# A change to a kernel

A Trainium2 kernel in Tile for eight cores. Each change is traced through the code before it is run; then its result is given, and at the end why.

## The inputs

From the reference program:

~~~python
kernel_name = 'mk_macaron_d1_jaxref_r8_b2c473'
_drawn_inputs = setup_float32
def setup_float32(seed: int=0):
    np.random.seed(seed)
    _w = jnp.asarray
    def _L0_attn_setup():
        import jax, jax.numpy as jnp
        import numpy as np
        HIDDEN = 512
        HEAD_DIM = 128
        N_Q_HEADS = 32
        N_KV_HEADS = 8
        SLIDING_WINDOW = 128
        ROPE_THETA = 10000.0
        BATCH, SEQ = (1, 256)
        def _rope(t, pos):
            d = t.shape[-1]
            half = d // 2
            inv_freq = ROPE_THETA ** (-jnp.arange(half, dtype=jnp.float32) / half)
            ang = pos[:, None].astype(jnp.float32) * inv_freq[None, :]
            cos = jnp.cos(ang)[None, :, None, :]
            sin = jnp.sin(ang)[None, :, None, :]
            t1, t2 = (t[..., :half], t[..., half:])
            return jnp.concatenate([t1 * cos - t2 * sin, t1 * sin + t2 * cos], axis=-1)
        key = jax.random.key(0)
        ks = jax.random.split(key, 5)
        w_scale = HIDDEN ** (-0.5)
        return {'x': jax.random.normal(ks[0], (BATCH, SEQ, HIDDEN), jnp.float32), 'wq': jax.random.normal(ks[1], (HIDDEN, N_Q_HEADS * HEAD_DIM), jnp.float32) * w_scale, 'wk': jax.random.normal(ks[2], (HIDDEN, N_KV_HEADS * HEAD_DIM), jnp.float32) * w_scale, 'wv': jax.random.normal(ks[3], (HIDDEN, N_KV_HEADS * HEAD_DIM), jnp.float32) * w_scale, 'wo': jax.random.normal(ks[4], (N_Q_HEADS * HEAD_DIM, HIDDEN), jnp.float32) * w_scale}
    _L0_attn_in = _L0_attn_setup()
    def _L0_ffn_setup():
        import jax, jax.numpy as jnp
        import numpy as np
        B, S, D, O, E, R = (2, 512, 512, 512, 8, 16)
        TOP_K = 2
        SCALING = 32.0 / 16.0
        key = jax.random.key(0)
        k = jax.random.split(key, 6)
        x = jax.random.normal(k[0], (B, S, D), dtype=jnp.float32)
        W_base = jax.random.normal(k[1], (O, D), dtype=jnp.float32) * 0.02
        b_base = jax.random.normal(k[2], (O,), dtype=jnp.float32) * 0.02
        W_router = jax.random.normal(k[3], (E, D), dtype=jnp.float32) * 0.01
        lora_A = jax.random.normal(k[4], (E, R, D), dtype=jnp.float32) * (1.0 / np.sqrt(D))
        lora_B = jax.random.normal(k[5], (E, O, R), dtype=jnp.float32) * 0.02
        return {'x': x, 'W_base': W_base, 'b_base': b_base, 'W_router': W_router, 'lora_A': lora_A, 'lora_B': lora_B}
    _L0_ffn_in = _L0_ffn_setup()
    _d = {'L0_attn_x': _L0_attn_in['x'], 'L0_attn_wq': _L0_attn_in['wq'], 'L0_attn_wk': _L0_attn_in['wk'], 'L0_attn_wv': _L0_attn_in['wv'], 'L0_attn_wo': _L0_attn_in['wo'], 'L0_ffn_W_base': _L0_ffn_in['W_base'], 'L0_ffn_b_base': _L0_ffn_in['b_base'], 'L0_ffn_W_router': _L0_ffn_in['W_router'], 'L0_ffn_lora_A': _L0_ffn_in['lora_A'], 'L0_ffn_lora_B': _L0_ffn_in['lora_B']}
    _x0 = _d['L0_attn_x']
    _d['L0_attn_x'] = jax.random.normal(jax.random.fold_in(jax.random.key(0), 1), (4, 256, 512), dtype=_x0.dtype)
    del _x0
    return _d
def setup_float32(seed=0):
    import zlib
    import numpy as np
    out = dict(_drawn_inputs(seed))
    spreads = {}
    factors = {}
    for name, (base, spread) in spreads.items():
        noise = np.random.default_rng([zlib.crc32(name.encode()), seed]).standard_normal(out[name].shape)
        drawn = base * np.exp(spread * noise) if base else spread * noise
        out[name] = jnp.asarray(drawn.astype(out[name].dtype))
    for name, factor in factors.items():
        out[name] = (out[name] * factor).astype(out[name].dtype)
    return out
def setup_inputs():
    return {k: jnp.asarray(v).astype(jnp.bfloat16) for k, v in setup_float32(0).items()}
~~~

## The kernel

This version passes the check below.

~~~python
import numpy as np
from concourse import bass, mybir
from concourse.masks import make_identity
from concourse.libnrt import (
    PhysicalAddress,
    get_dma_mask_from_physical,
    logical_to_physical_core_id,
)
F32 = mybir.dt.float32
BF16 = mybir.dt.bfloat16
U32 = mybir.dt.uint32
U16 = mybir.dt.uint16
ALU = mybir.AluOpType
ACTF = mybir.ActivationFunctionType
AX = mybir.AxisListType
POOL = mybir.EngineType.Pool
D = 512
NH = 16
NG = 4
EPS = 1e-5
NEG = -1.0e30
def input_shard_spec():
    b = ("core_a", "core_b")
    return {
        "L0_attn_x": (b, None, None),
        "L0_attn_wq": (None, "hbm"),
        "L0_attn_wk": (None, "hbm"),
        "L0_attn_wv": (None, "hbm"),
        "L0_attn_wo": ("hbm", None),
    }
def _bf16(a):
    import ml_dtypes
    return np.ascontiguousarray(a).astype(ml_dtypes.bfloat16)
def _tables():
    half = 64
    inv = 10000.0 ** (-np.arange(half, dtype=np.float64) / half)
    ang = np.arange(256, dtype=np.float64)[None, :] * inv[:, None]
    cos = np.concatenate([np.cos(ang), np.cos(ang)], 0)
    sin = np.concatenate([np.sin(ang), -np.sin(ang)], 0)
    sm = 128 ** -0.5
    i = np.arange(128)
    low = i[None, :] <= i[:, None]
    rope = np.concatenate([cos, sin, cos * sm, sin * sm], 1)
    masks = np.concatenate([np.ones((128, 128)), low.T.astype(np.float64), np.where(low, 0.0, NEG)], 1)
    return _bf16(np.concatenate([rope, masks], 1)), (~low).astype(np.uint16)
def _phys(arm, rank):
    base = arm.logical - arm.logical % 8
    return logical_to_physical_core_id(base + rank, arm.node_id_4, trn_type="TRN2")
def _route(arm, src, dst):
    ps, pd = _phys(arm, src), _phys(arm, dst)
    return PhysicalAddress.from_phys(pd), get_dma_mask_from_physical(ps, pd)
def kernel(tc, ins, outs):
    from contextlib import ExitStack
    nc = tc.nc
    x_d = ins["L0_attn_x"]
    wq_d, wk_d, wv_d, wo_d = (ins["L0_attn_" + n] for n in ("wq", "wk", "wv", "wo"))
    wb_d, bb_d, wr_d = ins["L0_ffn_W_base"], ins["L0_ffn_b_base"], ins["L0_ffn_W_router"]
    la_d, lb_d = ins["L0_ffn_lora_A"], ins["L0_ffn_lora_B"]
    out = outs[0]
    tabs, mask_u = _tables()
    tab_t = nc.inline_tensor(tabs, name="rope_and_masks")
    msk_t = nc.inline_tensor(mask_u, name="prev_mask")
    with ExitStack() as st:
        sb = st.enter_context(tc.sbuf_pool(name="sb", bufs=1))
        wk_ = st.enter_context(tc.sbuf_pool(name="work", bufs=2))
        ps = st.enter_context(tc.psum_pool(name="ps", bufs=1))
        def work(shape, dt, tag, bufs=None):
            kw = {} if bufs is None else {"bufs": bufs}
            return wk_.tile(shape, dt, tag=tag, name=tag, **kw)
        def psum(shape, tag, dt=F32):
            return ps.tile(shape, dt, tag=tag, name=tag, bufs={"q": 2, "s": 3, "t": 1, "o": 1, "y": 1}[tag])
        fin = [sb.tile([128, 3, n], BF16, name=f"fin{i}") for i, n in enumerate((D, D // 2, D // 2))]
        rcv = [sb.tile([128, D], BF16, name=f"rcv{t}") for t in range(2)]
        idn = sb.tile([128, 128], BF16, name="idn")
        hot = sb.tile([128, 256], BF16, name="hot")
        nc.vector.memset(hot[:], 0.5)
        make_identity(nc, idn[:])
        for f in fin:
            nc.vector.memset(f[:], 0.0)
        cc = st.enter_context(
            tc.collective(
                replica_groups=[list(range(8))],
                shared_outs=[fin[0][:], fin[1][:], fin[2][:], rcv[0][:], rcv[1][:]],
                sems=5,
            )
        )
        x_sb = sb.tile([128, 2, D], BF16, name="x_sb")
        wb_sb = sb.tile([128, 4, D], BF16, name="wb_sb")
        la_sb = sb.tile([128, D], BF16, name="la_sb")
        wr_sb = sb.tile([8, D], BF16, name="wr_sb")
        bb_bc = sb.tile([128, D], BF16, name="bb_bc")
        lb_sb = sb.tile([128, 4, 8, 16], BF16, name="lb_sb")
        ctab = sb.tile([128, 4 * 256 + 3 * 128], BF16, name="ctab")
        msk = sb.tile([128, 128], U16, name="msk")
        wk_sb = sb.tile([128, 4, D], BF16, name="wk_sb")
        wv_sb = sb.tile([128, 4, D], BF16, name="wv_sb")
        wq_sb = sb.tile([128, 4, 2048], BF16, name="wq_sb")
        wo_sb = sb.tile([128, NH, D], BF16, name="wo_sb")
        def load_wq(q):
            nc.sync.dma_start(
                out=wq_sb[:, :, q * 512 : (q + 1) * 512],
                in_=wq_d[:, q * 512 : (q + 1) * 512].rearrange("(k p) n -> p k n", p=128),
            )
        def load_wo(q):
            nc.sync.dma_start(
                out=wo_sb[:, q * 4 : (q + 1) * 4, :],
                in_=wo_d[q * 512 : (q + 1) * 512, :].rearrange("(h p) n -> p h n", p=128),
            )
        nc.sync.dma_start(out=x_sb[:, 0, :], in_=x_d[0, 0:128, :])
        nc.sync.dma_start(out=la_sb[:], in_=la_d[:, :, :].rearrange("e r d -> (e r) d"))
        nc.sync.dma_start(out=wb_sb[:], in_=wb_d[:, :].rearrange("(c p) d -> p c d", p=128))
        nc.sync.dma_start(out=bb_bc[:], in_=bb_d[:].rearrange("(a o) -> a o", a=1).to_broadcast([128, D]))
        nc.sync.dma_start(out=x_sb[:, 1, :], in_=x_d[0, 128:256, :])
        for c in range(4):
            nc.sync.dma_start(out=lb_sb[:, c], in_=lb_d[:, c * 128 : (c + 1) * 128, :].rearrange("e p r -> p e r"))
        nc.sync.dma_start(out=wk_sb[:], in_=wk_d[:, :].rearrange("(k p) n -> p k n", p=128))
        nc.sync.dma_start(out=ctab[:], in_=tab_t[:, :])
        load_wq(0)
        nc.sync.dma_start(out=wv_sb[:], in_=wv_d[:, :].rearrange("(k p) n -> p k n", p=128))
        load_wq(1)
        load_wq(2)
        load_wo(0)
        nc.sync.dma_start(out=msk[:], in_=msk_t[:, :])
        load_wq(3)
        load_wo(1)
        load_wo(2)
        load_wo(3)
        def bcast(a, n):
            return a.rearrange("p (o s) -> p o s", o=1).to_broadcast([128, n, a.shape[-1]])
        def rope_tab(j, t):
            return ctab[:, j * 256 + t * 128 : j * 256 + (t + 1) * 128]
        ONELOW, ADDM = ctab[:, 1024:1280], ctab[:, 1280:1408]
        IDN = idn[:]
        nc.gpsimd.dma_start(out=wr_sb[:], in_=wr_d[:, :])
        nc.scalar.preload_act_table_set("natural_log_exp_and_others")
        iota = sb.tile([128, 8], F32, name="iota")
        nc.gpsimd.iota(iota[:], [[1, 8]], base=0, channel_multiplier=0, allow_small_or_imprecise_dtypes=True)
        cb = sb.tile([128, 2], F32, name="cb")
        nc.vector.memset(cb[:, 0:1], EPS)
        nc.vector.memset(cb[:, 1:2], 1.0)
        wbT = sb.tile([128, 4, D], BF16, name="wbT")
        aT = sb.tile([128, 4, 136], BF16, name="aT")
        bT = sb.tile([128, D], BF16, name="bT")
        bh = sb.tile([128, D], F32, name="bh")
        na = sb.tile([128, 136], F32, name="na")
        aTc = sb.tile([128, 4, 136], BF16, name="aTc")
        ncw = sb.tile([128, D], F32, name="ncw")
        def keep_warm(n, cols=256, bank="y"):
            pt = psum([128, 512], bank)
            for _ in range(n):
                nc.tensor.matmul(pt[:, 0:cols], hot[:, 0:128], hot[:, 0:cols], start=True, stop=True)
        def stats(src, tag):
            mv = moments(src, tag)
            return mv, rstd(mv, tag)
        def moments(src, tag):
            s6 = work([128, 6], F32, "s6" + tag)
            mv = work([128, 2], F32, "mv" + tag)
            nc.vector.bn_stats(s6[:], src)
            nc.vector.bn_aggr(mv[:], s6[:])
            return mv
        def rstd(mv, tag):
            rs = work([128, 1], F32, "rs" + tag)
            nc.scalar.activation(rs[:], mv[:, 1:2], ACTF.Ln, bias=cb[:, 0:1])
            nc.scalar.activation(rs[:], rs[:], ACTF.Exp, scale=-0.5)
            return rs
        def transpose_z(z, dst, banks, first=0):
            n = 4 // len(banks)
            for b, tag in enumerate(banks):
                pt = psum([128, n, 128], tag, BF16)
                for k in range(n):
                    c = (b * n + k) * 128
                    nc.tensor.transpose(pt[:, k, :], z[:, c : c + 128], IDN)
                (nc.vector.tensor_copy if b != first else nc.scalar.copy)(dst[:, b * n : (b + 1) * n], pt[:])
        class Ffn:
            def __init__(self, xin, xbias, xout, tag, banks, wa=aT):
                self.wa = wa
                self.xin, self.xbias, self.xout, self.tag = xin, xbias, xout, tag
                self.bz, self.bh, self.bt, self.bb = banks
            def stat(self):
                self.moments()
                self.rstd()
            def moments(self):
                self.mv = moments(self.xin, self.tag)
            def rstd(self):
                self.rs = rstd(self.mv, self.tag)
            def center(self):
                self.z = work([128, D], BF16, "z", bufs=3)
                nc.vector.tensor_scalar(self.z[:], self.xin, self.mv[:, 0:1], None, ALU.subtract)
            def norm(self, first=0):
                self.zT = work([128, 4, 128], BF16, "zT")
                transpose_z(self.z, self.zT[:], self.bz, first)
            def turn(self):
                self.zT = work([128, 4, 128], BF16, "zT")
                n = 4 // len(self.bz)
                for b, tag in enumerate(self.bz):
                    pt = psum([128, n, 128], tag, BF16)
                    for k in range(n):
                        c = (b * n + k) * 128
                        nc.tensor.transpose(pt[:, k, :], self.xin[:, c : c + 128], IDN)
                    nc.scalar.copy(self.zT[:, b * n : (b + 1) * n], pt[:])
            def recenter(self):
                mr = work([128, 1], F32, "mr")
                nc.vector.tensor_mul(mr[:], self.mv[:, 0:1], self.rs[:])
                nc.vector.scalar_tensor_tensor(self.xbias, ncw[:], mr[:], self.xbias, ALU.mult, ALU.add)
            def route(self):
                self.ph = ph = psum([128, 136], self.bh)
                for k in range(4):
                    nc.tensor.matmul(ph[:], self.zT[:, k, :], self.wa[:, k, :], start=k == 0, stop=k == 3)
            def top2(self):
                ph = self.ph
                lg = work([128, 8], F32, "lg")
                mx = work([128, 8], F32, "mx")
                mi = work([128, 8], U32, "mi")
                mf = work([128, 2], F32, "mf")
                dl = work([128, 1], F32, "dl")
                w1 = work([128, 1], F32, "w1")
                e2 = work([128, 8], F32, "e2")
                df = work([128, 8], F32, "df")
                we = work([128, 8], F32, "we")
                nc.vector.tensor_copy(lg[:], ph[:, 128:136])
                nc.vector.max(mx[:], lg[:])
                nc.vector.tensor_sub(dl[:], mx[:, 1:2], mx[:, 0:1])
                self.r = lg, mx, mi, mf, w1, e2, df, we
                self.dl = dl
            def soft(self):
                w1 = self.r[4]
                nc.scalar.activation(w1[:], self.dl[:], ACTF.Exp, scale=self.rs[:])
                nc.scalar.activation(w1[:], w1[:], ACTF.Ln, bias=cb[:, 1:2])
                nc.scalar.activation(w1[:], w1[:], ACTF.Exp, scale=-1.0)
            def gate(self, between=None):
                lg, mx, mi, mf, w1, e2, df, we = self.r
                nc.vector.max_index(mi[:], mx[:], lg[:])
                if between:
                    between()
                nc.vector.tensor_copy(mf[:], mi[:, 0:2])
                nc.vector.tensor_scalar(e2[:], iota[:], mf[:, 1:2], None, ALU.is_equal)
                nc.vector.scalar_tensor_tensor(df[:], iota[:], mf[:, 0:1], e2[:], ALU.is_equal, ALU.subtract)
            def gate_pool(self):
                lg, mx, mi, mf, w1, e2, df, we = self.r
                e1 = work([128, 8], F32, "e1")
                nc.vector.max_index(mi[:], mx[:], lg[:])
                nc.gpsimd.tensor_copy(mf[:], mi[:, 0:2])
                nc.gpsimd.tensor_scalar(e2[:], iota[:], mf[:, 1:2], None, ALU.is_equal)
                nc.gpsimd.tensor_scalar(e1[:], iota[:], mf[:, 0:1], None, ALU.is_equal)
                nc.gpsimd.tensor_sub(df[:], e1[:], e2[:])
                nc.gpsimd.tensor_scalar(df[:], df[:], w1[:], None, ALU.mult)
                nc.gpsimd.tensor_add(we[:], df[:], e2[:])
            def weigh(self):
                lg, mx, mi, mf, w1, e2, df, we = self.r
                nc.vector.scalar_tensor_tensor(we[:], df[:], w1[:], e2[:], ALU.mult, ALU.add)
                self.scale_lora()
            def scale_lora(self):
                ph, we = self.ph, self.r[-1]
                self.hw = hw = work([128, 8, 16], BF16, "hw")
                nc.vector.tensor_mul(
                    hw[:],
                    ph[:, 0:128].rearrange("p (e r) -> p e r", e=8),
                    we[:].rearrange("p (e o) -> p e o", o=1).to_broadcast([128, 8, 16]),
                )
            def base(self, ks=range(4)):
                if 0 in ks:
                    self.pb = psum([128, D], self.bb)
                for k in ks:
                    nc.tensor.matmul(self.pb[:], self.zT[:, k, :], wbT[:, k, :], start=k == 0, stop=False)
            def lora(self):
                self.lora_turn()
                self.lora_copy()
            def lora_turn(self):
                self.pt = psum([128, 128], self.bt, BF16)
                nc.tensor.transpose(self.pt[:], self.hw[:].rearrange("p e r -> p (e r)"), IDN)
            def lora_copy(self):
                self.hT = work([128, 128], BF16, "hT")
                nc.scalar.copy(self.hT[:], self.pt[:])
            def base_half(self, i):
                pb = psum([128, 256], "q")
                for k in range(4):
                    nc.tensor.matmul(pb[:], self.zT[:, k, :], wbT[:, k, i * 256 : i * 256 + 256], start=k == 0, stop=False)
                return pb
            def finish_half(self, i, pb):
                cols = slice(i * 256, i * 256 + 256)
                nc.tensor.matmul(pb[:], self.hT[:], bT[:, cols], start=False, stop=True)
                nc.vector.scalar_tensor_tensor(x3h[i][:], pb[:], self.rs[:], self.xbias[:, cols], ALU.mult, ALU.add)
            def finish(self):
                nc.tensor.matmul(self.pb[:], self.hT[:], bT[:], start=False, stop=True)
                nc.vector.scalar_tensor_tensor(self.xout, self.pb[:], self.rs[:], self.xbias, ALU.mult, ALU.add)
        x1 = [sb.tile([128, D], F32, name=f"x1_{t}") for t in range(2)]
        x2 = [sb.tile([128, D], BF16, name=f"x2_{t}") for t in range(2)]
        x3 = [sb.tile([128, D], BF16, name="x3_0"), None]
        xb = [sb.tile([128, D], F32, name=f"xb_{t}") for t in range(2)]
        xc = [sb.tile([128, D], F32, name=f"xc_{t}") for t in range(2)]
        z2T = [sb.tile([128, 4, 128], BF16, name=f"z2T_{t}") for t in range(2)]
        kr = [sb.tile([128, NG, 128], BF16, name=f"kr_{t}") for t in range(2)]
        v0 = sb.tile([128, D], BF16, name="v0")
        dv = sb.tile([128, D], BF16, name="dv")
        n2 = {}
        mv2 = {}
        def stat2(t):
            mv2[t] = moments(x1[t][:], "n")
        def rstd2(t):
            n2[t] = mv2[t], rstd(mv2[t], "n")
        z2 = {}
        def center2(t):
            mv, rs = n2[t]
            z2[t] = work([128, D], BF16, "z", bufs=3)
            nc.vector.tensor_scalar(z2[t][:], x1[t][:], mv[:, 0:1], rs[:], ALU.subtract, ALU.mult)
        def norm2(t, banks):
            transpose_z(z2[t], z2T[t][:], banks)
        class Rope:
            def __init__(self, t, dst, tab):
                self.cos, self.sin = bcast(rope_tab(tab, t), 4), bcast(rope_tab(tab + 1, t), 4)
                self.dst = dst
            def evac(self, pq):
                self.qb = work([128, 4, 128], BF16, "qb", bufs=3)
                nc.scalar.copy(self.qb[:], pq[:])
            def low(self, eng):
                self.rb = work([128, 4, 128], BF16, "rb", bufs=4)
                eng.tensor_mul(self.rb[0:64], self.qb[64:128], self.sin[64:128])
            def high(self, eng):
                eng.tensor_mul(self.rb[64:128], self.qb[0:64], self.sin[0:64])
            def cosine(self):
                self.ra = work([128, 4, 128], BF16, "ra", bufs=4)
                nc.vector.tensor_mul(self.ra[:], self.qb[:], self.cos)
            def add(self):
                nc.vector.tensor_add(self.dst, self.ra[:], self.rb[:])
        def project(pq, w, c0, t, heads):
            for hh in heads:
                c = c0 + hh * 128
                for k in range(4):
                    nc.tensor.matmul(pq[:, hh, :], w[:, k, c : c + 128], z2T[t][:, k, :], start=k == 0, stop=k == 3)
        rk = [Rope(t, kr[t][:], 2) for t in range(2)]
        def K(t, bank):
            pk = psum([128, 4, 128], bank)
            project(pk, wk_sb, 0, t, range(4))
            rk[t].evac(pk)
        def V(t, bank):
            pv = psum([128, D], bank)
            for k in range(4):
                nc.tensor.matmul(pv[:], z2T[t][:, k, :], wv_sb[:, k, :], start=k == 0, stop=k == 3)
            if t == 0:
                nc.scalar.copy(v0[:], pv[:])
            else:
                nc.vector.tensor_sub(dv[:], pv[:], v0[:])
        qr, pq, rq, pn, pT, oT, sc, nm, pe, ls = {}, {}, {}, {}, {}, {}, {}, {}, {}, {}
        def Q(u, half):
            t, g = divmod(u, 4)
            if half == 0:
                pq[u] = psum([128, 4, 128], "q")
            project(pq[u], wq_sb, g * 512, t, range(half * 2, half * 2 + 2))
            if half == 1:
                qr[u] = work([128, 4, 128], BF16, "qr", bufs=4)
                rq[u] = Rope(t, qr[u][:], 0)
                rq[u].evac(pq[u])
        def S(j):
            t, pr = divmod(j, 8)
            g = pr // 2
            u = j // 2
            q = qr[u]
            hs = (pr % 2) * 2
            if t == 0:
                s = psum([128, 2, 128], "s")
                nc.tensor.matmul(s[:], IDN, bcast(ADDM, 2), start=True, stop=False, skip_group_check=True)
                for hh in range(2):
                    nc.tensor.matmul(s[:, hh, :], q[:, hs + hh, :], kr[0][:, g, :], start=False, stop=True, skip_group_check=True)
                sc[j] = s[:]
            else:
                s = psum([128, 2, 256], "s")
                for hh in range(2):
                    for b in range(2):
                        nc.tensor.matmul(s[:, hh, b * 128 : (b + 1) * 128], q[:, hs + hh, :], kr[b][:, g, :], start=True, stop=True)
                sc[j] = s[:, :, 128:256]
                sc[j, 0] = s[:, :, 0:128]
        def M0(j):
            if j >= 8:
                nc.vector.copy_predicated(sc[j], bcast(msk[:], 2), sc[j, 0])
        def M1(j):
            nm[j] = work([128, 2], F32, "nm", bufs=4)
            nc.vector.tensor_reduce(nm[j][:], sc[j], AX.X, ALU.max, negate=True)
        def E(j):
            pe[j] = work([128, 2, 128], BF16, "p", bufs=4)
            ls[j] = work([128, 2], F32, "l", bufs=4)
            for hh in range(2):
                nc.scalar.activation(
                    pe[j][:, hh, :], sc[j][:, hh, :], ACTF.Exp, bias=nm[j][:, hh : hh + 1], accum_out=ls[j][:, hh : hh + 1]
                )
        def N(j):
            if j >= 16:
                return
            ri = work([128, 2], F32, "ri", bufs=4)
            nc.vector.reciprocal(ri[:], ls[j][:])
            pn[j] = work([128, 2, 128], BF16, "pn", bufs=4)
            nc.gpsimd.tensor_mul(pn[j][:], pe[j][:], ri[:].rearrange("p (a o) -> p a o", o=1).to_broadcast([128, 2, 128]))
        def T(j):
            t = j // 8
            pt = psum([128, 2, 128], "q" if j > 8 and j % 2 else "t", BF16)
            for hh in range(2):
                nc.tensor.transpose(pt[:, hh, :], pn[j][:, hh, :], IDN)
            pT[j] = work([128, t + 1, 2, 128], BF16, f"pT{t}", bufs=3)
            if t == 0:
                nc.vector.tensor_copy(pT[j][:, 0], pt[:])
            else:
                nc.vector.tensor_mul(
                    pT[j][:],
                    pt[:].rearrange("p (o h) s -> p o h s", o=1).to_broadcast([128, 2, 2, 128]),
                    ONELOW.rearrange("p (k o s) -> p k o s", k=2, o=1).to_broadcast([128, 2, 2, 128]),
                )
        po = {}
        def PV(j):
            t, pr = divmod(j, 8)
            g = pr // 2
            po[j] = psum([128, 2, 128], "q" if j > 8 and j % 2 else "o")
            nc.tensor.matmul(po[j][:], v0[:, g * 128 : (g + 1) * 128], pT[j][:, 0], start=True, stop=t == 0)
            if t:
                nc.tensor.matmul(po[j][:], dv[:, g * 128 : (g + 1) * 128], pT[j][:, 1], start=False, stop=True)
        def O(j):
            oT[j] = work([128, 2, 128], BF16, "oT", bufs=3)
            nc.scalar.copy(oT[j][:], po[j][:])
        y = {}
        def W(j):
            t, pr = divmod(j, 8)
            if pr == 0:
                y[t] = psum([128, D], "y")
            for hh in range(2):
                h = pr * 2 + hh
                nc.tensor.matmul(y[t][:], oT[j][:, hh, :], wo_sb[:, h, :], start=h == 0, stop=h == NH - 1)
        y_sb = [sb.tile([128, D], BF16, name=f"y_sb{t}") for t in range(2)]
        xy = [sb.tile([128, D], BF16, name=f"xy{t}") for t in range(2)]
        exch_inc = {}
        def send(t):
            nc.scalar.copy(y_sb[t][:], y[t][:])
            for arm in tc.SwitchCoreId([POOL]):
                rank = arm.logical % 8
                pa, mask = _route(arm, rank, rank ^ 1)
                cc.remote_dma(
                    rcv[t][:], y_sb[t][:], remote_sem=cc.sems[t],
                    pid=pa.pnc, routing_id=pa.rid, dma_engine_mask=mask,
                )
            exch_inc[t] = bin(mask).count("1")
        def keep(t):
            (nc.vector if t else nc.gpsimd).tensor_add(xy[t][:], x1[t][:], y_sb[t][:])
        def receive(t):
            cc.wait_inc(cc.sems[t], exch_inc[t], acquire=[rcv[t][:]])
            nc.vector.tensor_add(x2[t][:], xy[t][:], rcv[t][:])
        def with_bias(t):
            nc.gpsimd.tensor_add(xc[t][:], x1[t][:], bh[:])
        def with_own(t):
            nc.gpsimd.tensor_add(xc[t][:], xc[t][:], y_sb[t][:])
        def with_peer(t):
            nc.gpsimd.tensor_add(xc[t][:], xc[t][:], rcv[t][:])
        x3h = [sb.tile([128, 256], BF16, name=f"x3h{i}") for i in range(2)]
        cuts = [
            (x3[0], slice(0, 128), slice(0, D)),
            (x3h[0], slice(128, 256), slice(0, 256)),
            (x3h[1], slice(128, 256), slice(256, 512)),
        ]
        def give(*which):
            for arm in tc.SwitchCoreId([POOL]):
                rank = arm.logical % 8
                if rank >= 2:
                    pa, mask = _route(arm, rank, 0)
                    half = slice(rank % 2 * 64, rank % 2 * 64 + 64)
                    for i in which:
                        cc.remote_dma(
                            fin[i][half, rank // 2 - 1, :], cuts[i][0][half, :], remote_sem=cc.sems[2 + i],
                            pid=pa.pnc, routing_id=pa.rid, dma_engine_mask=mask,
                        )
            for i in which:
                src, rows, cols = cuts[i]
                nc.scalar.dma_start(out=out[0, rows, cols], in_=src[:])
        def take(i):
            src, rows, cols = cuts[i]
            for arm in tc.SwitchCoreId([POOL]):
                rank = arm.logical % 8
                if rank == 0:
                    total = sum(bin(_route(arm, r, 0)[1]).count("1") for r in range(2, 8))
                    cc.wait_inc(cc.sems[2 + i], total, acquire=[fin[i][:]])
            nc.sync.dma_start(out=out[1:4, rows, cols].rearrange("b p d -> p b d"), in_=fin[i][:])
        st.enter_context(tc.manual_schedule())
        pool, dve = nc.gpsimd, nc.vector
        f1 = [
            Ffn(x_sb[:, 0, :], xb[0][:], x1[0][:], "a0", ("t", "s", "t", "q")),
            Ffn(x_sb[:, 1, :], xb[1][:], x1[1][:], "a1", ("o", "s", "o", "y")),
        ]
        f2 = [
            Ffn(x2[0][:], xc[0][:], x3[0][:], "c0", ("s", "s", "s", "q"), aTc),
            Ffn(x2[1][:], xc[1][:], None, "c1", ("st", "s", "o", "q"), aTc),
        ]
        def wb_turn(k, copy):
            pw = psum([128, 4, 128], "s", BF16)
            for c in range(4):
                nc.tensor.transpose(pw[:, c, :], wb_sb[:, c, k * 128 : (k + 1) * 128], IDN)
            src = pw[:].rearrange("p a b -> p (a b)")
            if copy == "dve":
                nc.vector.tensor_scalar(wbT[:, k, :], src, 0.5, None, ALU.mult)
            else:
                nc.scalar.mul(wbT[:, k, :], src, 0.5)
        keep_warm(11)
        f1[0].stat()
        f1[0].center()
        pt = psum([128, 4, 136], "y", BF16)
        for k in range(4):
            nc.tensor.transpose(pt[:, k, 0:128], la_sb[:, k * 128 : (k + 1) * 128], IDN)
        for k in range(4):
            nc.tensor.transpose(pt[:, k, 128:136], wr_sb[:, k * 128 : (k + 1) * 128], IDN[0:8, 0:8])
        nc.scalar.copy(aT[:], pt[:])
        keep_warm(3, 128, "o")
        f1[0].norm(first=1)
        wb_turn(0, "act")
        wb_turn(1, "dve")
        f1[0].route()
        f1[0].top2()
        f1[0].soft()
        f1[0].gate(lambda: wb_turn(2, "dve"))
        wb_turn(3, "act")
        f1[0].base(range(3))
        f1[0].weigh()
        pool.tensor_scalar(bh[:], bb_bc[:], 0.5, None, ALU.mult)
        pool.tensor_add(xb[0][:], x_sb[:, 0, :], bh[:])
        pool.tensor_add(xb[1][:], x_sb[:, 1, :], bh[:])
        pt = psum([128, 4, 128], "o", BF16)
        for c in range(4):
            nc.tensor.transpose(pt[:, c, :], lb_sb[:, c].rearrange("p e r -> p (e r)"), IDN)
        f1[0].base(range(3, 4))
        f1[0].lora_turn()
        nc.scalar.copy(bT[:], pt[:].rearrange("p a b -> p (a b)"))
        f1[0].lora_copy()
        f1[1].stat()
        f1[1].center()
        f1[0].finish()
        f1[1].norm()
        pt = psum([128, 136], "t")
        for k in range(4):
            nc.tensor.matmul(pt[:], hot[:, 0:128], aT[:, k, :], start=k == 0, stop=k == 3)
        nc.scalar.mul(na[:], pt[:], -2.0 / D)
        pool.tensor_add(aTc[:], aT[:], bcast(na[:], 4))
        pcw = psum([128, D], "q")
        for k in range(4):
            nc.tensor.matmul(pcw[:], hot[:, 0:128], wbT[:, k, :], start=k == 0, stop=k == 3)
        f1[1].route()
        f1[1].base()
        stat2(0)
        rstd2(0)
        f1[1].top2()
        center2(0)
        f1[1].soft()
        f1[1].gate()
        norm2(0, "ts")
        nc.scalar.mul(ncw[:], pcw[:], -2.0)
        f1[1].weigh()
        pk = psum([128, 4, 128], "s")
        project(pk, wk_sb, 0, 0, range(2))
        f1[1].lora_turn()
        f1[1].lora_copy()
        project(pk, wk_sb, 0, 0, range(2, 4))
        rk[0].evac(pk)
        f1[1].finish()
        table = {}
        def at(i, slot, *fs):
            table.setdefault((i, slot), []).extend(fs)
        def run(i, slot):
            for f in table.get((i, slot), ()):
                f()
        for u in range(8):
            hi = dve
            at(2 * u - 8, "q", lambda u=u: Q(u, 0))
            at(2 * u - 7, "q", lambda u=u: Q(u, 1))
            at(2 * u - 6, "rope" if u < 6 else "q", lambda u=u: rq[u].low(pool), lambda u=u, hi=hi: rq[u].high(hi), lambda u=u: rq[u].cosine())
            at(2 * u - 5 if u else -6, "rope" if u < 6 else "q", lambda u=u: rq[u].add())
            if u == 0:
                at(-6, "rope", lambda: stat2(1))
        at(-8, "rope", lambda: rk[0].low(pool), lambda: rk[0].high(dve), lambda: rk[0].cosine())
        at(-8, "rope", lambda: rk[0].add())
        at(-5, "x", lambda: V(0, "q"))
        at(-5, "rope", lambda: rstd2(1))
        at(-3, "rope", lambda: center2(1))
        at(-2, "x", lambda: norm2(1, "t"))
        at(-1, "x", lambda: K(1, "y"))
        at(1, "rope", lambda: rk[1].low(pool), lambda: rk[1].high(dve), lambda: rk[1].cosine())
        at(2, "rope", lambda: rk[1].add())
        at(5, "x", lambda: V(1, "q"))
        at(9, "x", lambda: keep(0))
        at(-4, "x", lambda: with_bias(0), lambda: with_bias(1))
        at(13, "q", lambda: with_own(0))
        at(13, "x", lambda: receive(0), lambda: with_peer(0))
        at(14, "x", lambda: f2[0].moments(), lambda: f2[0].turn())
        at(15, "x", lambda: f2[0].route(), lambda: f2[0].top2(), lambda: f2[0].gate())
        def on(f, j):
            if 0 <= j < 16:
                f(j)
        for i in range(-8, 17):
            on(O, i - 1)
            on(E, i + 3)
            on(N, i + 2)
            on(S, i + 4)
            run(i, "q")
            on(M0, i + 4)
            if i < 4:
                on(M1, i + 4)
                run(i, "rope")
                on(T, i + 1)
            else:
                on(T, i + 1)
                on(M1, i + 4)
                run(i, "rope")
            if i < 8:
                on(W, i - 1)
                run(i, "x")
                on(PV, i)
            else:
                on(PV, i)
                on(W, i - 1)
                run(i, "x")
            run(i, "y")
            if i == 8:
                send(0)
        send(1)
        with_own(1)
        f2[0].base()
        f2[0].rstd()
        f2[0].soft()
        f2[0].recenter()
        keep(1)
        f2[0].weigh()
        f2[0].lora()
        f2[0].finish()
        give(0)
        receive(1)
        with_peer(1)
        keep_warm(6, 256, "s")
        f2[1].turn()
        f2[1].moments()
        f2[1].rstd()
        f2[1].route()
        f2[1].top2()
        f2[1].soft()
        f2[1].gate()
        pb = [f2[1].base_half(i) for i in range(2)]
        keep_warm(4, 256, "s")
        f2[1].weigh()
        f2[1].lora()
        f2[1].recenter()
        take(0)
        for i in range(2):
            f2[1].finish_half(i, pb[i])
        give(1, 2)
        take(1)
        take(2)
~~~

## The check

Each version is built for the chip and then run in the instruction-level simulator with its race detector on. The run must end, and the outputs must be finite and agree with the reference within bounds. A version can fail by a data race, a semaphore race, a deadlock, NaN or inf, wrong values, a read of memory that it has not written, or a refusal by the build. The simulator fills memory that was never written with NaN and refuses most reads of bytes that still belong to an earlier tile. Tile gives a tile its slot at its first write; tiles of one tag take their slots in the order in which the code first writes them, while other ready work may be reordered; a deadlock over slots is found when the kernel is built.

## Change 1, to the kernel above

~~~diff
--- before.py
+++ after.py
@@ -189,7 +189,7 @@
             def norm(self, first=0):
                 self.zT = work([128, 4, 128], BF16, "zT")
                 transpose_z(self.z, self.zT[:], self.bz, first)
-            def turn(self):
+            def turn(self, copy):
                 self.zT = work([128, 4, 128], BF16, "zT")
                 n = 4 // len(self.bz)
                 for b, tag in enumerate(self.bz):
@@ -197,11 +197,17 @@
                     for k in range(n):
                         c = (b * n + k) * 128
                         nc.tensor.transpose(pt[:, k, :], self.xin[:, c : c + 128], IDN)
-                    nc.scalar.copy(self.zT[:, b * n : (b + 1) * n], pt[:])
+                    copy(self.zT[:, b * n : (b + 1) * n], pt[:])
             def recenter(self):
                 mr = work([128, 1], F32, "mr")
                 nc.vector.tensor_mul(mr[:], self.mv[:, 0:1], self.rs[:])
                 nc.vector.scalar_tensor_tensor(self.xbias, ncw[:], mr[:], self.xbias, ALU.mult, ALU.add)
+            def recenter_pool(self):
+                mr = work([128, 1], F32, "mr")
+                sh = work([128, D], F32, "sh")
+                nc.gpsimd.tensor_mul(mr[:], self.mv[:, 0:1], self.rs[:])
+                nc.gpsimd.tensor_scalar(sh[:], ncw[:], mr[:], None, ALU.mult)
+                nc.gpsimd.tensor_add(self.xbias, self.xbias, sh[:])
             def route(self):
                 self.ph = ph = psum([128, 136], self.bh)
                 for k in range(4):
@@ -235,10 +241,12 @@
                 nc.vector.tensor_copy(mf[:], mi[:, 0:2])
                 nc.vector.tensor_scalar(e2[:], iota[:], mf[:, 1:2], None, ALU.is_equal)
                 nc.vector.scalar_tensor_tensor(df[:], iota[:], mf[:, 0:1], e2[:], ALU.is_equal, ALU.subtract)
+            def index(self):
+                lg, mx, mi = self.r[:3]
+                nc.vector.max_index(mi[:], mx[:], lg[:])
             def gate_pool(self):
                 lg, mx, mi, mf, w1, e2, df, we = self.r
                 e1 = work([128, 8], F32, "e1")
-                nc.vector.max_index(mi[:], mx[:], lg[:])
                 nc.gpsimd.tensor_copy(mf[:], mi[:, 0:2])
                 nc.gpsimd.tensor_scalar(e2[:], iota[:], mf[:, 1:2], None, ALU.is_equal)
                 nc.gpsimd.tensor_scalar(e1[:], iota[:], mf[:, 0:1], None, ALU.is_equal)
@@ -481,7 +489,7 @@
             Ffn(x_sb[:, 1, :], xb[1][:], x1[1][:], "a1", ("o", "s", "o", "y")),
         ]
         f2 = [
-            Ffn(x2[0][:], xc[0][:], x3[0][:], "c0", ("s", "s", "s", "q"), aTc),
+            Ffn(x2[0][:], xc[0][:], x3[0][:], "c0", ("s", "s", "s", "y"), aTc),
             Ffn(x2[1][:], xc[1][:], None, "c1", ("st", "s", "o", "q"), aTc),
         ]
         def wb_turn(k, copy):
@@ -580,9 +588,10 @@
         at(9, "x", lambda: keep(0))
         at(-4, "x", lambda: with_bias(0), lambda: with_bias(1))
         at(13, "q", lambda: with_own(0))
-        at(13, "x", lambda: receive(0), lambda: with_peer(0))
-        at(14, "x", lambda: f2[0].moments(), lambda: f2[0].turn())
-        at(15, "x", lambda: f2[0].route(), lambda: f2[0].top2(), lambda: f2[0].gate())
+        at(12, "x", lambda: receive(0))
+        at(13, "x", lambda: with_peer(0))
+        at(14, "x", lambda: f2[0].moments())
+        at(16, "x", lambda: f2[0].rstd(), lambda: f2[0].recenter())
         def on(f, j):
             if 0 <= j < 16:
                 f(j)
@@ -614,30 +623,32 @@
                 send(0)
         send(1)
         with_own(1)
+        f2[0].turn(nc.vector.tensor_copy)
+        keep(1)
+        f2[0].route()
+        f2[0].top2()
+        f2[0].index()
+        f2[0].soft()
         f2[0].base()
-        f2[0].rstd()
-        f2[0].soft()
-        f2[0].recenter()
-        keep(1)
-        f2[0].weigh()
-        f2[0].lora()
-        f2[0].finish()
-        give(0)
         receive(1)
         with_peer(1)
-        keep_warm(6, 256, "s")
-        f2[1].turn()
+        f2[0].gate_pool()
+        f2[1].turn(nc.scalar.copy)
         f2[1].moments()
         f2[1].rstd()
+        f2[1].recenter_pool()
         f2[1].route()
         f2[1].top2()
         f2[1].soft()
         f2[1].gate()
         pb = [f2[1].base_half(i) for i in range(2)]
-        keep_warm(4, 256, "s")
+        keep_warm(4, 256, "t")
+        f2[0].scale_lora()
+        f2[0].lora()
         f2[1].weigh()
+        f2[0].finish()
         f2[1].lora()
-        f2[1].recenter()
+        give(0)
         take(0)
         for i in range(2):
             f2[1].finish_half(i, pb[i])
~~~

### Trace

**Step 1. Inventory of the diff, in order.**
- `turn(self, copy)`: the PSUM to `zT` evacuation uses the engine passed in.
- `recenter_pool`: a Pool form of `recenter`; tag `mr` and new tag `sh` ([128, 512] F32, 2 slots).
- `index`: `max_index` leaves `gate_pool`, which keeps tag `e1`, not used before.
- `f2[0]` banks: base accumulator `"q"` becomes `"y"`.
- Table: `receive(0)` moves from 13 to 12. `turn`, `route`, `top2` and `gate` leave slots 14 and 15. `rstd` and `recenter` of `f2[0]` go to slot 16.
- Tail: reordered. `f2[0]` is gated on Pool, `give(0)` follows `receive(1)`, one `keep_warm` is removed and the other uses `"t"`.

**Step 2. `turn`.** Are both callers updated? They are `f2[0].turn(nc.vector.tensor_copy)` and `f2[1].turn(nc.scalar.copy)`, and no table entry still calls `turn`. For `f2[0]`, `bz = "s"`, so n = 4 and the copy is [128,4,128] bf16 from PSUM to SBUF. For `f2[1]`, `bz = "st"`, so n = 2 with two copies into `zT[:, 0:2]` and `zT[:, 2:4]`. The Trainium skill's PSUM page lets both VectorE and ScalarE read any dtype at an element-aligned address. The transposes read `x2[t]`, written by `receive(t)` earlier in the code each time.

**Step 3. Loop table.** Does slot 16 run? `range(-8, 17)` ends at 16, where `W(15)` comes before `run(16, "x")`, so it does. At i = 8 `send(0)` sets `exch_inc[0]`; at 9 `keep(0)` writes `xy[0]`; at 12 `receive(0)` waits on `sems[0]` and writes `x2[0]`. At 13 `with_own(0)` adds `y_sb[0]`, then `with_peer(0)` adds `rcv[0]`, acquired at 12. At 14 `moments` writes `mv`. At 16 `rstd` writes `rs`, and `recenter` reads `mv`, `rs`, `ncw` and `xc[0]`. All of them have writers before that point: `ncw` comes from the prologue, and `xc[0]` from slots -4 and 13. Every input is in place.

**Step 4. Can the earlier wait block the pair?** Pool work after i = 12, such as `N(15)` at 13, can queue behind the wait. The peer's send to this core is at i = 8, before the peer's own `receive(0)` at 12, and it needs nothing from this core's later work. Both sides issue the send first, so no cycle arises.

**Step 5. Bank `"y"`, one slot.** `y[1]` is filled by `W(8)` to `W(15)`; its last matmul is at i = 16 and its reader is `nc.scalar.copy(y_sb[t][:], y[t][:])` in `send(1)`. `f2[0].base()` comes after that. Nothing allocates `"y"` later, because the remaining `keep_warm` names `"t"`. The group starts in `base`, stays open during other matmuls, and stops in `finish`. Could another group's start clear its written bits? The zero region is one bank, and those other groups sit in `q`, `s`, `t`, so the partial sum survives.

**Step 6. Bank `"s"`, three slots.** After `S(15)` the order is the `f2[0]` turn tile, the `f2[0]` `ph`, the first `f2[1]` turn tile, the `f2[1]` `ph`, and the `f2[0]` lora transpose. Taken in rotation they are 0, 1, 2, 0, 1. The fourth needs only the first copy finished. The fifth would need `f2[0].ph` released, whose last reader is `f2[0].scale_lora()`, placed before `f2[0].lora()`. With another free choice, slot 2 is released by the `f2[1]` copy. No allocation awaits a later reader.

**Step 7. Banks `q`, `t`, `o`.** `base_half` takes both `q` slots; their prior holders are T and PV of odd j, ending with j = 15, read by the `pT` write and by `O(15)` at i = 16. `f2[0].base` no longer holds one. Bank `t` holds the second `f2[1]` turn tile and then the `keep_warm` tile, which is never read. Bank `o` receives the `f2[1]` lora transpose after `O(14)`. Nothing collides.

**Step 8. Pool gate.** Is anything read before its writer? `index()` writes `mi` on DVE and `soft()` writes `w1` on ACT using `dl` and `rs`; both precede `gate_pool()`. That computes `e2`, `e1`, `df = e1 - e2`, `df *= w1`, `we = df + e2`, the formula of `gate` plus `weigh`. `scale_lora` takes `self.r[-1]`, which is `we`. Operands are SBUF only, F32 with a U32 source cast in `tensor_copy`, so Pool never touches PSUM. The skill does not list `is_equal` in a Pool `tensor_scalar`; this form is a residual build risk. Pool reading the preceding Pool result uses the same partitions, hence the same core, and Tile also orders it.

**Step 9. `recenter_pool`.** Before it come `with_peer(1)`, `moments` and `rstd` of `f2[1]`. It forms `xc[1] + ncw*mr`, the same value as `recenter`, with F32 SBUF operands. DVE reads `xc[1]` in `finish_half`, later in code, so Tile adds the dependency. `mr` has two slots and its prior user is the slot 16 `recenter`. `sh` adds 4 KiB; the printed persistent tiles are roughly 100 KiB and the work tiles some tens of KiB, well under 208 KiB.

**Step 10. Two FFNs alive at once.** Tags `lg`, `mx`, `mi`, `mf`, `w1`, `e2`, `df`, `we`, `hw`, `hT`, `zT` have two slots. `f2[0]` and `f2[1]` hold one each; the earlier holders are the `f1` pair, long consumed. First writes keep order: Pool writes `mf` for `f2[0]` before `f2[1].gate()` in code, and `f2[0].scale_lora()` writes `hw` before `f2[1].weigh()`. Two live tiles fit two slots.

**Step 11. Queue cycles in the tail.** PE runs the `f2[0]` route and base, the `f2[1]` turn, route and halves, then the `f2[0]` lora transpose, which waits for DVE's `scale_lora`, which waits for Pool's `gate_pool`. Pool's predecessors there are `receive(1)` and `with_peer(1)`, which need only the peer's `send(1)`. DVE's wait in `receive(1)` comes after the `index` on which Pool depends. ACT's `soft` for `f2[0]` precedes its `f2[1]` copies. Every edge points backward in code.

**Step 12. `give(0)` after `receive(1)`.** `f2[0].finish()` writes `x3[0]` before `give(0)`. Rank 0's `take(0)` waits on `sems[2]` for ranks 2 to 7; their `give(0)` needs nothing from rank 0's later work. Rank 0's later `finish_half` is PE and DVE work with Pool inputs already issued. Each semaphore keeps its single wait and the same increments, so no other increment can meet it. `keep(1)` still precedes `receive(1)`, which reads `xy[1]`.

**Step 13. Weighing.** No fault was found. The riskiest new access is `f2[0].base()` in the single `"y"` bank, closed by the copy in `send(1)` ahead of it. The residue is whether the builder accepts the Pool compare, and a small chance of an unseen collective detail. The forecast is a pass.

Verdict before the run: it passes the check (chance of passing: 87 in 100).

### Result

The version passed the check.

## Why change 1 passed

A near version deadlocked:

~~~text
concourse.bass_interp.DeadlockException: Deadlock detected!
Tile q_2239 (needed by I-2240, InstMatmult from kernel.py::285) is waiting for a slot of tag 'q' (without tag= or offset=, a tile's tag is its name) of pool 'ps' (bufs=2); all of that tag's slots are held by q_2174, q_2234.
If the tiles on a line above must be live at the same time, raise bufs= for their tag or give some of them another tag.
Core 0, ins I-2241, InstMatmult from kernel.py::285 deadlocked waiting for instruction I-2240, InstMatmult from kernel.py::285 to start in instruction I-2241
[cut]
~~~

From that version to this one:

~~~diff
--- before.py
+++ after.py
@@ -490,5 +490,5 @@
         ]
         f2 = [
-            Ffn(x2[0][:], xc[0][:], x3[0][:], "c0", ("s", "s", "s", "q"), aTc),
+            Ffn(x2[0][:], xc[0][:], x3[0][:], "c0", ("s", "s", "s", "y"), aTc),
             Ffn(x2[1][:], xc[1][:], None, "c1", ("st", "s", "o", "q"), aTc),
         ]
@@ -643,5 +643,5 @@
         f2[1].gate()
         pb = [f2[1].base_half(i) for i in range(2)]
-        keep_warm(4, 256, "s")
+        keep_warm(4, 256, "t")
         f2[0].scale_lora()
         f2[0].lora()
~~~

The tightest place is the pair of accumulators from `pb = [f2[1].base_half(i) for i in range(2)]`. Each allocates a "q" tile, and the code gives "q" two slots. Both stay live until `finish_half`. In the passing version `f2[0].base()` accumulates in "y" instead. The one "y" slot is free by then, because `send(1)` has copied `y[1]` out, and no later line takes "y".

In the near version `f2[0]` has "q" as its last bank. Its accumulator opens in `f2[0].base()` and closes only in `f2[0].finish()`, written after both halves. That makes three live tiles on two slots. The message says so: `q_2239` waits while "all of that tag's slots are held by q_2174, q_2234". Counted from the hunk headers, line 285 is the matmul in `base_half`. So `q_2239` is the second half and `q_2234` the first, with four matmuls between them, and `q_2174` is the `f2[0]` accumulator, the only other "q" tile still open. The release needs `finish()`, which stands behind the blocked matmul.

The rule, from the message and the code: tiles of one tag that are live together need that many slots. The `keep_warm` tile does not enter this wait; its bank change alone is not run. The starting kernel also used "q" for both, but there `f2[0].finish()` ran before `base_half`.

The trace in hindsight. The forecast was right. Step 7 decided it, with "`f2[0].base` no longer holds one", together with step 5, which frees "y".

Step 4 is false: "`N(15)` at 13, can queue behind the wait". `cc.wait_inc` here executes nothing and holds no engine; later accesses of `rcv[0]` wait. The first of these on Pool is `with_peer(0)`, written after `N(15)` in trip 13. `N(15)` can be late only through its own DVE reciprocal, which is written after the DVE add of `receive(0)`.

Step 11 is false: "Pool's predecessors there are `receive(1)` and `with_peer(1)`". `receive(1)` puts nothing on Pool; its add is `nc.vector.tensor_add`. The absence of a cycle still holds.

Step 8 left the Pool `is_equal` open as a build risk; the pass settles that the builder accepts it, and nothing about the chip.

To carry over. When a reordering keeps one accumulator open across the allocation of others of the same PSUM tag, count the tiles live together against that tag's `bufs`, and, where `tc.manual_schedule` fixes the order as here, check that a line releasing one of them is written ahead of the allocation that needs its slot.
